# A change to a kernel

A Trainium2 kernel in raw Bass. Each change is traced through the code before it is run; then its result is given, and at the end why.

## The inputs

From the reference program:

~~~python
kernel_name = 'mk_seq_postln_d1_jaxref_r4_5ff36b'
~~~

The reference program's inputs, by name, type and shape:

~~~text
L0_attn_x: float32 [8, 512, 256]
L0_attn_W_disp: float32 [256, 256]
L0_attn_W_val: float32 [256, 256]
L0_attn_rel_pos_emb: float32 [64, 16]
L0_attn_strain_fused_w: float32 [32, 16]
L0_attn_strain_fused_b: float32 [32]
L0_attn_pos_proj_w: float32 [16, 16]
L0_attn_bond_out_w: float32 [1, 16]
L0_attn_damage_out_w: float32 [1, 16]
L0_attn_damage_out_b: float32 [1]
L0_attn_c_proj_w: float32 [256, 256]
L0_ffn_W1: float32 [1024, 256]
L0_ffn_b1: float32 [1024]
L0_ffn_W2: float32 [256, 1024]
L0_ffn_b2: float32 [256]
~~~

## The kernel

This version passes the check below. Parts that the changes do not touch are left out, as marked.

~~~python
import concourse.bass as bass
from concourse import mybir
from concourse.alu_op_type import AluOpType as ALU
from contextlib import ExitStack
ACT = mybir.ActivationFunctionType
AX_X = mybir.AxisListType.X
F32 = mybir.dt.float32
P = 128
B, T, C = 8, 512, 256
NH, HS, BD = 16, 16, 16
W = 64
FF = 4 * C
# ... lines 13 to 15 left out
CC = C // P
TB = T // P
KB = T // W
MS = W // 4
SLOTS = 8
BAND = 2 * W
# ... lines 22 to 27 stand in the diff
def on_vector(w):
    return sum(1 for v in range(w) if v not in POOL_SLOTS)
def on_pool(w):
    return w - on_vector(w)
ND, NP_ = on_vector(W), on_pool(W)
def gelu_groups():
    groups, w = [], 0
    while w < W:
        pair = w not in POOL_SLOTS and w % 4 < 3 and w + 1 not in POOL_SLOTS
# ... lines 37 to 41 left out
def gelus_through(w):
    return sum(1 for first, _ in GELUS if first <= w)
def first_token(w):
    return W - 4 - 4 * (w // 4)
def post_ln_block(nc, xT, x_rows, w_disp, w_valT, relT, strain_wT, strain_b, pos_wT, bond_w, damage_w,
                  damage_b, c_projT, w1T, b1, w2T, b2, out):
    scratch = nc.dram_tensor("band_scratch", (KB, W, NH * BAND), F32, kind="Internal").ap()
    with ExitStack() as ctx:
        def sb(name, *shape):
            return ctx.enter_context(nc.sbuf_tensor(name, list(shape), F32))
        def sem(name):
            return ctx.enter_context(nc.semaphore(name))
        ring = sb("ring", P, SLOTS, HG, T)
        G = sb("G", P, HG, W + T)
        xg = sb("xg", P, CC, T)
        xv = sb("xv", P, CC, W + T)
        lg_sb = sb("lg_sb", P, 2, T)
        L = sb("L", P, TB * HG, 2, W, HPG)
        E_ = sb("E_", P, TB, NH, W)
# ... lines 61 to 63 left out
        o_sb = sb("o_sb", P, 2, C)
        oT_sb = sb("oT_sb", P, 2, CC, P)
        xt = sb("xt", P, TB, C)
        x1T = sb("x1T", P, CC, HALF)
        hT = sb("hT", P, FC, HALF)
        mx = sb("mx", P, TB * NH)
        rden = sb("rden", P, 2, NH)
        stats = sb("stats", P, 2 * TB, 6)
        mv = sb("mv", P, 2 * TB, 2)
        ve = sb("ve", P, 2 * TB)
        rstd = sb("rstd", P, 2 * TB)
        minus_half = sb("minus_half", P, 1)
        Wc = sb("Wc", P, CC, HG, P)
        wv = sb("wv", P, CC, C)
        cp = sb("cp", P, CC, C)
        w1 = sb("w1", P, CC, FF)
        w2 = sb("w2", P, FC, C)
# ... lines 81 to 83 left out
        mask = sb("mask", P, W)
        posb = sb("posb", P, W)
# ... lines 86 to 88 left out
        b2_sb = sb("b2_sb", P, C)
# ... lines 90 to 93 left out
        rel = ring[0:16, 1, 2, 0:W]
        wtmp = hT[:].rearrange("p a b -> p (a b)")
        def ps(name):
            return ctx.enter_context(nc.psum_tensor(name, [P, 512], F32))
        lg_ps = [ps("lg_ps0"), ps("lg_ps1")]
        lt_ps = ps("lt_ps")
# ... lines 100 to 106 stand in the diff
        tern_step, tern_done = sem("tern_step"), sem("tern_done")
        scratch_zero = sem("scratch_zero")
        xg_in, xv_in, xt_in = sem("xg_in"), sem("xv_in"), sem("xt_in")
        g_full, g_evac = sem("g_full"), sem("g_evac")
        diff_dve, diff_pool = sem("diff_dve"), sem("diff_pool")
        gelu_done, slot_used = sem("gelu_done"), sem("slot_used")
        lg_evac = sem("lg_evac")
# ... lines 114 to 120 stand in the diff
        v_full, v_evac = sem("v_full"), sem("v_evac")
        ot_full, ot_evac = sem("ot_full"), sem("ot_evac")
        cp_full, sum_done, stat_done = sem("cp_full"), sem("sum_done"), sem("stat_done")
        aggr_done, ve_done, rstd_done = sem("aggr_done"), sem("ve_done"), sem("rstd_done")
        norm_done = sem("norm_done")
        xt_full, xt_evac, b2_added = sem("xt_full"), sem("xt_evac"), sem("b2_added")
        h_full, h_gelu = sem("h_full"), sem("h_gelu")
        f2_full = sem("f2_full")
        stored = sem("stored")
        def wait(eng, s, n):
# ... lines 131 to 142 stand in the diff
            def load(dst, src, s):
                sp.dma_start(dst, src).then_inc(s, 16)
            load(wd, w_disp.rearrange("(g p) c -> p g c", p=64), loads_a)
            load(xg[:], xT[0].rearrange("(c p) t -> p c t", p=P), xg_in)
            load(rel, relT, loads_a)
            sp.wait_ge(zeros_done, 1)
            for h in range(HPG):
                load(bdiag[16 * h:16 * h + 16, 32 * h:32 * h + 32], strain_wT, loads_a)
                load(ppw[:, h, 0:16], pos_wT, loads_a)
                load(sbias[32 * h:32 * h + 32, :], strain_b.rearrange("(f a) -> f a", a=1), loads_a)
                for kind, src in ((0, bond_w), (1, damage_w)):
                    row = 32 * h + 16 * kind
                    dst = bass.AP(tensor=wlog[:].tensor, offset=row * 128 + 16 * kind + h, ap=[[128, 16], [36, 4], [1, 1]])
                    with nc.allow_non_contiguous_dma(reason="64 weights, once"):
                        load(dst, bass.AP(tensor=src.tensor, offset=0, ap=[[1, 16], [0, 4], [1, 1]]), loads_a)
            load(dbias[:, 0:1], damage_b.partition_broadcast(P), loads_b)
            load(b2_sb[:], b2.partition_broadcast(P), loads_b)
            load(b1_sb[:], b1, loads_b)
            load(wv[:], w_valT.rearrange("(c p) n -> p c n", p=P), loads_b)
            load(cp[:], c_projT.rearrange("(c p) n -> p c n", p=P), loads_b)
            load(w1[:], w1T.rearrange("(c p) n -> p c n", p=P), loads_c)
            load(w2[:], w2T.rearrange("(c p) n -> p c n", p=P), loads_c)
            sp.wait_ge(zeros_done, 2)
            ez = E_[:, :, :, :].rearrange("p a b c -> p (a b c)")
# ... lines 167 to 200 stand in the diff
        def _(act):
            act.wait_ge(loads_b, 80)
            nc.scalar.mul(dbias[:, 1:2], dbias[:, 0:1], 0.5).then_inc(prep_done, 1)
            act.wait_ge(loads_c, 32)
            nc.scalar.activation(wtmp, w1[:].rearrange("p a b -> p (a b)"), ACT.Abs,
                                 accum_out=tern[:, 0:1]).then_inc(tern_sum, 1)
# ... lines 207 to 215 stand in the diff
                        wait(act, diff_pool, NP_ * j + on_pool(w + n))
                        nc.scalar.activation(v, v, ACT.Gelu, bias=posb[:, w:w + 1]).then_inc(gelu_done, 1)
                    else:
# ... lines 219 to 254 stand in the diff
        def strain_operands(w):
            k, lo = W - 1 - w, first_token(w)
            return ring[:, w % SLOTS, :, lo:T], G[:, :, W + lo - k:W + T - k], G[:, :, W + lo:W + T]
        @block.gpsimd
        def _(pool):
            nc.gpsimd.memset(ones[:], 1.0).then_inc(tern_step, 1)
            pool.wait_ge(tern_step, 1)
            nc.gpsimd.affine_select(out=ident[:], in_=ones[:], pattern=[[-1, P]], compare_op=ALU.is_equal, fill=0.0,
                                    base=0, channel_multiplier=1).then_inc(prep_done, 1)
            nc.gpsimd.memset(mask[:], 0.0).then_inc(tern_step, 1)
            pool.wait_ge(tern_step, 2)
            nc.gpsimd.affine_select(out=mask[:], in_=mask[:], pattern=[[1, W]], compare_op=ALU.is_ge, fill=MASKED,
                                    base=1 - W, channel_multiplier=1).then_inc(prep_done, 1)
# ... lines 268 to 312 stand in the diff
            for z in (ring[0:64, 1, 0, 0:P], ring[0:16, 1, 1, 0:P], wlog[:]):
                ins = nc.vector.memset(z, 0.0)
            ins.then_inc(zeros_done, 1)
            nc.vector.memset(E_[:], 0.0).then_inc(zeros_done, 1)
            for z in (G[:, :, 0:W], xv[:, :, 0:W], lg_ps[0][:], lg_ps[1][:]):
                ins = nc.vector.memset(z, 0.0)
            ins.then_inc(zeros_done, 1)
            dve.wait_ge(wc_made, 1)
            for c in range(CC):
                ins = nc.vector.tensor_copy(Wc[:, c, :, :].rearrange("p g n -> p (g n)"), ms_ps[c][:])
            ins.then_inc(wc_made, 1)
            dve.wait_ge(pos_made, 1)
            nc.vector.tensor_scalar(posb[:], lt_ps[:, 0:W], sbias[:, 0:1], None, ALU.add).then_inc(pos_made, 1)
            def ternary():
                def step(ins):
                    steps[0] += 1
                    ins.then_inc(tern_step, 1)
# ... lines 330 to 332 left out
                step(nc.vector.tensor_scalar(tern[:, 2:4], o_ps[:, 0:2], 1.0 / (FF * C), 1e-8, ALU.mult, ALU.max))
                step(nc.vector.reciprocal(tern[:, 4:6], tern[:, 2:4]))
                for n, wt in enumerate((w1, w2)):
                    v = wt[:].rearrange("p a b -> p (a b)")
                    r = wtmp
                    step(nc.vector.tensor_scalar(r, v, tern[:, 4 + n:5 + n], MAGIC, ALU.mult, ALU.add))
                    step(nc.vector.tensor_scalar(r, r, MAGIC, 1.0, ALU.subtract, ALU.min))
                    step(nc.vector.scalar_tensor_tensor(out=r, in0=r, scalar=-1.0, in1=v, op0=ALU.max, op1=ALU.subtract))
                    step(nc.vector.tensor_tensor(v, v, r, ALU.add))
                nc.vector.tensor_copy(tern[:, 6:7], tern[:, 4:5]).then_inc(tern_done, 1)
            def g_copy(j):
                for hg in range(HG):
                    wait(dve, g_full, 4 * j + hg + 1)
                    if hg == 0:
                        wait(dve, diff_pool, NP_ * j)
                        wait(dve, diff_dve, ND * j)
# ... lines 349 to 354 stand in the diff
                                               op1=ALU.subtract).then_inc(diff_dve, 1)
            def logits_out(j, m):
                wait(dve, slot_used, 64 * j + 4 * m + 4)
                wait(dve, lt_full, 16 * j + m - 1)
                nc.vector.tensor_copy(lg_sb[:, m % 2, :], lg_ps[m % 2][:]).then_inc(lg_evac, 1)
            def logits_turned(j, m):
                wait(dve, lt_full, 16 * j + m + 1)
                if m == 0:
                    wait(dve, logit_done, 1 * j)
                nc.vector.tensor_copy(L[:, :, :, 4 * m:4 * m + 4, :].rearrange("p g y w h -> p g y (w h)"),
                                      lt_ps[:].rearrange("p (g y r) -> p g y r", g=TB * HG, y=2)).then_inc(lt_evac, 1)
# ... lines 366 to 489 stand in the diff
            pe.wait_ge(loads_a, 16 * (2 + 5 * HPG))
            pe.wait_ge(zeros_done, 3)
            for c in range(CC):
                for hg in range(HG):
                    ins = nc.tensor.matmul(ms_ps[c][:, hg * P:(hg + 1) * P], wd[:, hg, c * P:(c + 1) * P], bdiag,
                                           start=True, stop=True)
            ins.then_inc(wc_made, 1)
            nc.tensor.matmul(lt_ps[:, 0:W], ppw.rearrange("p h f -> p (h f)"), rel, start=True,
                             stop=True).then_inc(pos_made, 1)
            pe.wait_ge(wc_made, 2)
            def project_g(j, hg):
                if hg == 0:
                    wait(pe, xg_in, 16 * j + 16)
                    wait(pe, pt_evac, 16 * j - 16)
# ... lines 504 to 510 stand in the diff
            def slot_logits(j, w):
                wait(pe, gelu_done, NG * j + gelus_through(w))
                m, s = w // 4, w % 4
                if s == 0:
                    wait(pe, lg_evac, 16 * j + m - 1)
                lo = first_token(w)
                for hg in range(HG):
                    ins = nc.tensor.matmul(lg_ps[m % 2][32 * hg:32 * hg + 32, lo:T], wlog[:, s, :],
                                           ring[:, w % SLOTS, hg, lo:T], start=(s == 0), stop=(s == 3))
                ins.then_inc(slot_used, 1)
            def turn_logits(j, m):
                wait(pe, lg_evac, 16 * j + m + 1)
                wait(pe, lt_evac, 16 * j + m)
                for tb in range(TB):
                    ins = nc.tensor.transpose(lt_ps[:, tb * P:(tb + 1) * P], lg_sb[:, m % 2, tb * P:(tb + 1) * P], ident[:])
# ... lines 526 to 536 stand in the diff
                        ins = nc.tensor.matmul(ms_ps[n % 2][:, i * C:(i + 1) * C], xv[:, c, W * kb:W * kb + P],
# ... lines 538 to 558 stand in the diff
                        ins = nc.tensor.matmul(o_ps[64 * half:64 * half + 64, col:col + VW],
                                               pt_sb[:, n % 2, h, 64 * half:64 * half + 64],
# ... lines 561 to 655 stand in the diff
            for hg in range(HG):
                project_g(0, hg)
            pe.wait_ge(prep_done, 5)
            pe.wait_ge(loads_b, 80)
            batches(pe, body)
def kernel(**inputs):
# ... lines 662 to 689 left out
    result = nc.dram_tensor("out_0", (B, T, C), F32, kind="ExternalOutput").ap()
# ... lines 691 to 693 left out
~~~

## The check

Each version is built for the chip and then run in the instruction-level simulator with its race detector on. The run must end, and the outputs must be finite and agree with the reference within bounds. A version can fail by a data race, a semaphore race, a deadlock, NaN or inf, wrong values, a read of memory that it has not written, or a refusal by the build. The simulator fills memory that was never written with NaN and refuses most reads of bytes that still belong to an earlier tile. The race detector takes semaphore waits and drains, with what follows from them, as order. Queue order serves between TensorE's matmuls and transposes, except in the row-tile case below; on another engine it does not order a compute instruction's write after an earlier compute instruction's read, whatever the distance. It also counts as data races, when nothing orders them, two engines on one PSUM bank and 32-partition quadrant, reads included; two matmuls from different row tiles of one tiling mode into one bank and quadrant; and two Pool instructions in which different Q7 cores both read or both write the same 16 partitions, the cores being counted from each operand's start partition. A wait on an engine's compute instruction covers its earlier compute instructions. Most reads of SBUF or PSUM bytes last written under another tensor's name are refused, padding included.

## Change 1, to the kernel above

~~~diff
--- before.py
+++ after.py
@@ -22,6 +22,11 @@
 VW = HS + 1
 FC = FF // P
 HALF = 2 * P
+LEAD = 6
+TANH, COMBINE, MASK, MAXIMUM, EXP = 5, 7, 9, 10, 15
+VALUES = 8
+BANDS = 21
+TURN0, HIDDEN0, FEED0, TURN1, NEXT_G, HIDDEN1 = 41, 43, 49, 53, 54, 59
 MAGIC = 1.5 * 2.0 ** 23
 MASKED = -1e30
 POOL_SLOTS = frozenset(w for w in range(W) if w % 8 in (2, 4, 7))
@@ -100,7 +105,7 @@
         pt_ps = [ps("pt_ps0"), ps("pt_ps1")]
         o_ps = ps("o_ps")
         ms_ps = [ps("ms_ps0"), ps("ms_ps1")]
-        g_ps = [pt_ps[0], pt_ps[1], o_ps, pt_ps[0]]
+        g_ps = [pt_ps[0], pt_ps[1], o_ps, ms_ps[1]]
         loads_a, loads_b, loads_c = sem("loads_a"), sem("loads_b"), sem("loads_c")
         zeros_done, prep_done = sem("zeros_done"), sem("prep_done")
         wc_made, pos_made, tern_sum, tern_tot = sem("wc_made"), sem("pos_made"), sem("tern_sum"), sem("tern_tot")
@@ -114,7 +119,7 @@
         lt_full, lt_evac = sem("lt_full"), sem("lt_evac")
         tanh_done, logit_done, masked = sem("tanh_done"), sem("logit_done"), sem("masked")
         max_done, sub_done, exp_done = sem("max_done"), sem("sub_done"), sem("exp_done")
-        skew_out = sem("skew_out")
+        skew_out = [sem(f"skew_out{i}") for i in range(TB)]
         band_in = [sem(f"band_in{i}") for i in range(4)]
         pt_full, pt_evac, pv_done = sem("pt_full"), sem("pt_evac"), sem("pv_done")
         den_done, o_norm = sem("den_done"), sem("o_norm")
@@ -131,12 +136,13 @@
             if not isinstance(n, int) or n > 0:
                 eng.wait_ge(s, n)
         def batches(eng, body):
-            body(0, main=True, post=False, ahead=True)
-            body(1, main=True, post=True, ahead=True)
+            body(0, main=True, post=False, late=False, ahead=True)
+            body(1, main=True, post=True, late=False, ahead=True)
             with eng.Fori(2, B - 1) as j:
-                body(j, main=True, post=True, ahead=True)
-            body(B - 1, main=True, post=True, ahead=False)
-            body(B, main=False, post=True, ahead=False)
+                body(j, main=True, post=True, late=True, ahead=True)
+            body(B - 1, main=True, post=True, late=True, ahead=False)
+            body(B, main=False, post=True, late=True, ahead=False)
+            body(B + 1, main=False, post=False, late=True, ahead=False)
         block = ctx.enter_context(nc.Block())
         @block.sync
         def _(sp):
@@ -167,34 +173,37 @@
             zdst = scratch.rearrange("k r n -> (k r) n").rearrange("(a p) n -> p a n", p=P)
             for a in range(2):
                 sp.dma_start(zdst[:, 2 * a:2 * a + 2, :], ez.rearrange("p (a n) -> p a n", a=2)).then_inc(scratch_zero, 16)
-            def body(j, main, post, ahead):
+            def body(j, main, post, late, ahead):
                 if ahead:
                     wait(sp, g_full, 4 * j + 4)
                     load(xg[:], xT[bass.ds(j + 1, 1)].rearrange("a (c p) t -> p (a c) t", p=P), xg_in)
-                if not post:
+                if not (post or late):
                     sp.wait_ge(scratch_zero, 32)
                 if post:
                     wait(sp, v_full, 4 * j - 4)
                     load(xv[:, :, W:W + T], xT[bass.ds(j - 1, 1)].rearrange("a (c p) t -> p (a c) t", p=P), xv_in)
+                if late:
+                    wait(sp, norm_done, 8 * j - 8)
+                    load(out[bass.ds(j - 2, 1)].rearrange("a (n p) c -> p (a n) c", p=P), xt[:], stored)
+                if post:
                     wait(sp, stored, 16 * j - 16)
                     load(xt[:], x_rows[bass.ds(j - 1, 1)].rearrange("a (n p) c -> p (a n) c", p=P), xt_in)
-                    wait(sp, exp_done, 1 * j)
                     wait(sp, pv_done, 16 * j - 16)
                     for tb in range(TB):
+                        wait(sp, exp_done, 4 * j - 4 + tb + 1)
                         for half in range(2):
                             src = E_[64 * half:64 * half + 64, tb, :, :]
                             dst = bass.AP(tensor=scratch.tensor, offset=(2 * tb + half) * W * NH * BAND + 1,
                                           ap=[[NH * BAND + 1, W], [BAND, NH], [1, W]])
-                            sp.dma_start(dst, src).then_inc(skew_out, 16)
-                    wait(sp, skew_out, 128 * j)
+                            sp.dma_start(dst, src).then_inc(skew_out[tb], 16)
                     for n in range(TB * HG):
                         tb, hg = n // HG, n % HG
+                        if hg == 0:
+                            wait(sp, skew_out[tb], 32 * j)
                         wait(sp, pt_full, 16 * j - 16 + max(n - 3, 0))
                         src = scratch[2 * tb:2 * tb + 2, :, hg * HPG * BAND:(hg + 1) * HPG * BAND]
                         load(band[:, n % 4, :, :].rearrange("p h n -> p (h n)"),
                              src.rearrange("k r n -> (k r) n"), band_in[n % 4])
-                    wait(sp, norm_done, 8 * j)
-                    load(out[bass.ds(j - 1, 1)].rearrange("a (n p) c -> p (a n) c", p=P), xt[:], stored)
             batches(sp, body)
             sp.wait_ge(stored, 16 * B)
         @block.scalar
@@ -207,9 +216,9 @@
             act.wait_ge(tern_sum, 1)
             nc.scalar.activation(wtmp, w2[:].rearrange("p a b -> p (a b)"), ACT.Abs,
                                  accum_out=tern[:, 1:2]).then_inc(tern_sum, 1)
-            def gelus(j, first, last):
+            def gelu(j, step):
                 for w, n in GELUS:
-                    if not first <= w < last:
+                    if w != step:
                         continue
                     v = ring[:, w % SLOTS:w % SLOTS + n, :, first_token(w):T].rearrange("p s g t -> p (s g) t")
                     if w in POOL_SLOTS:
@@ -219,36 +228,34 @@
                         wait(act, diff_dve, ND * j + on_vector(w + n))
                         nc.scalar.activation(v, v, ACT.Gelu).then_inc(gelu_done, 1)
             def hidden_gelu(j, n):
-                wait(act, h_full, 8 * j - 8 + n + 1)
-                if n >= 4:
-                    wait(act, f2_full, 4 * j - 4 + 2)
-                elif n == 0:
-                    wait(act, f2_full, 4 * j - 4)
+                wait(act, h_full, 8 * j + n + 1)
+                if n == 4:
+                    wait(act, f2_full, 4 * j + 2)
+                if n == 0:
+                    wait(act, f2_full, 4 * j)
                 for i in range(2):
                     f = 2 * (n % 4) + i
-                    ins = nc.scalar.activation(hT[:, f, :], ms_ps[(n + 1 + n // 4) % 2][:, i * HALF:(i + 1) * HALF],
+                    ins = nc.scalar.activation(hT[:, f, :], ms_ps[(n + 1) % 2][:, i * HALF:(i + 1) * HALF],
                                                ACT.Gelu, bias=b1_sb[:, f:f + 1])
                 ins.then_inc(h_gelu, 1)
-            def body(j, main, post, ahead):
-                for m in range(MS):
-                    if post and m == 2:
+            def body(j, main, post, late, ahead):
+                for step in range(W):
+                    if main:
+                        gelu(j, step)
+                    if post and step == TANH:
                         wait(act, lt_evac, 16 * j)
                         nc.scalar.activation(L[:, :, 1, :, :], L[:, :, 1, :, :], ACT.Tanh,
                                              bias=dbias[:, 1:2], scale=0.5).then_inc(tanh_done, 1)
-                    if post and m == 4:
+                    if post and step == EXP:
                         wait(act, sub_done, 1 * j)
-                        e = E_[:].rearrange("p a b c -> p (a b c)")
-                        nc.scalar.activation(e, e, ACT.Exp).then_inc(exp_done, 1)
-                    if main:
-                        gelus(j, 4 * m, 4 * m + 2)
-                    if post and m in (12, 14):
-                        hidden_gelu(j, 2 * m - 24)
-                        hidden_gelu(j, 2 * m - 23)
-                    if main:
-                        gelus(j, 4 * m + 2, 4 * m + 4)
-                    if post and m in (12, 14):
-                        hidden_gelu(j, 2 * m - 22)
-                        hidden_gelu(j, 2 * m - 21)
+                        for tb in range(TB):
+                            e = E_[:, tb, :, :].rearrange("p b c -> p (b c)")
+                            nc.scalar.activation(e, e, ACT.Exp).then_inc(exp_done, 1)
+                    for n in range(4):
+                        if post and step == HIDDEN0 + 1 + n + n // 2:
+                            hidden_gelu(j - 1, n)
+                        if post and step == HIDDEN1 + 1 + n:
+                            hidden_gelu(j - 1, 4 + n)
             act.wait_ge(prep_done, 5)
             act.wait_ge(pos_made, 2)
             batches(act, body)
@@ -268,45 +275,45 @@
             nc.gpsimd.memset(minus_half[:], -0.5).then_inc(prep_done, 1)
             nc.gpsimd.memset(V1[:, :, :, HS:VW], 1.0).then_inc(prep_done, 1)
             pool.wait_ge(prep_done, 5)
-            def strains(j, m):
-                for w in range(4 * m, 4 * m + 4):
-                    if w in POOL_SLOTS:
-                        wait(pool, g_evac, 4 * j + 4)
-                        wait(pool, slot_used, 64 * j + w - SLOTS + 1)
-                        out_w, past, now = strain_operands(w)
-                        nc.gpsimd.tensor_tensor(out_w, past, now, ALU.subtract).then_inc(diff_pool, 1)
+            def strain(j, w):
+                if w in POOL_SLOTS:
+                    wait(pool, g_evac, 4 * j + 4)
+                    wait(pool, slot_used, 64 * j + w - SLOTS + 1)
+                    out_w, past, now = strain_operands(w)
+                    nc.gpsimd.tensor_tensor(out_w, past, now, ALU.subtract).then_inc(diff_pool, 1)
             def rstd_of(j, n):
-                wait(pool, ve_done, 8 * j - 8 + n + 1)
+                wait(pool, ve_done, 8 * j + n + 1)
                 nc.gpsimd.tensor_tensor(rstd[:, n:n + 1], ve[:, n:n + 1], minus_half[:], ALU.pow).then_inc(rstd_done, 1)
             def add_b2(j, half):
-                wait(pool, xt_full, 2 * j - 2 + half + 1)
+                wait(pool, xt_full, 2 * j + half + 1)
                 for n in range(2):
                     ins = nc.gpsimd.tensor_tensor(xt[:, 2 * half + n, :], xt[:, 2 * half + n, :], b2_sb[:], ALU.add)
                 ins.then_inc(b2_added, 1)
-            def body(j, main, post, ahead):
-                for m in range(MS):
-                    if post and m == 3:
+            def body(j, main, post, late, ahead):
+                for step in range(W):
+                    if main and step < W - LEAD:
+                        strain(j, step + LEAD)
+                    if ahead and step >= W - LEAD:
+                        strain(j + 1, step + LEAD - W)
+                    if late and step in (3, 4):
+                        rstd_of(j - 2, 3 + step)
+                    if post and step == MASK:
                         wait(pool, logit_done, 1 * j)
                         nc.gpsimd.tensor_tensor(E_[:, 0, :, :], E_[:, 0, :, :],
                                                 mask[:].unsqueeze(1).to_broadcast([P, NH, W]),
                                                 ALU.add).then_inc(masked, 1)
-                    if post and 9 <= m < 13:
-                        rstd_of(j, m - 9)
-                    if post and m == 12:
-                        add_b2(j, 0)
-                    if post and m == 14:
-                        rstd_of(j, 4)
-                        rstd_of(j, 5)
-                        add_b2(j, 1)
-                    if main and m < MS - 1:
-                        strains(j, m + 1)
-                    if ahead and m == MS - 1:
-                        strains(j + 1, 0)
-                    if post and m == MS - 1:
-                        rstd_of(j, 6)
-                        rstd_of(j, 7)
+                    for tb in range(TB):
+                        if post and step == BANDS + 12 + 5 * tb:
+                            rstd_of(j - 1, tb)
+                    if post and step in (FEED0 + 4, FEED0 + 5):
+                        rstd_of(j - 1, step - FEED0)
+                    if post and step == TURN0 + 3:
+                        add_b2(j - 1, 0)
+                    if post and step == TURN1 + 3:
+                        add_b2(j - 1, 1)
             pool.wait_ge(pos_made, 2)
-            strains(0, 0)
+            for w in range(LEAD):
+                strain(0, w)
             batches(pool, body)
         @block.vector
         def _(dve):
@@ -349,6 +356,8 @@
                     nc.vector.tensor_copy(G[:, hg, W:W + T], g_ps[hg][:]).then_inc(g_evac, 1)
                 wait(dve, g_evac, 4 * j + 4)
             def strain(j, w):
+                if w in POOL_SLOTS:
+                    return
                 wait(dve, slot_used, 64 * j + w - SLOTS + 1)
                 out_w, past, now = strain_operands(w)
                 nc.vector.scalar_tensor_tensor(out=out_w, in0=past, scalar=posb[:, w:w + 1], in1=now, op0=ALU.add,
@@ -366,124 +375,128 @@
             e_rows = E_[:].rearrange("p a b c -> p (a b) c")
             def combine(j):
                 wait(dve, tanh_done, 1 * j)
-                wait(dve, skew_out, 128 * j - 128)
+                for tb in range(TB):
+                    wait(dve, skew_out[tb], 32 * j - 32)
                 for h in range(HPG):
                     ins = nc.vector.scalar_tensor_tensor(
                         out=E_[:].rearrange("p a (g h) w -> p (a g) h w", h=HPG)[:, :, h, :], in0=L[:, :, 1, :, h],
                         scalar=-5.0, in1=L[:, :, 0, :, h], op0=ALU.mult, op1=ALU.add)
                 ins.then_inc(logit_done, 1)
-            def less_maximum(j):
+            def maximum(j):
                 wait(dve, masked, 1 * j)
                 nc.vector.tensor_reduce(mx[:], e_rows, AX_X, ALU.max).then_inc(max_done, 1)
+            def less_maximum(j):
                 wait(dve, max_done, 1 * j)
                 nc.vector.tensor_tensor(e_rows, e_rows, mx[:].unsqueeze(2).to_broadcast([P, TB * NH, W]),
                                         ALU.subtract).then_inc(sub_done, 1)
             def values_out(j, n):
-                wait(dve, v_full, 4 * j - 4 + n + 1)
+                wait(dve, v_full, 4 * j + n + 1)
                 nc.vector.tensor_copy(V1[:, 2 * n:2 * n + 2, :, 0:HS].rearrange("p k h d -> p (k h) d"),
                                       ms_ps[n % 2][:].rearrange("p (k d) -> p k d", d=HS)).then_inc(v_evac, 1)
             def band_turned(j, n):
-                wait(dve, pt_full, 16 * j - 16 + n + 1)
-                wait(dve, pv_done, 16 * j - 16 + max(n - 1, 0))
+                wait(dve, pt_full, 16 * j + n + 1)
+                wait(dve, pv_done, 16 * j + max(n - 1, 0))
                 nc.vector.tensor_copy(pt_sb[:, n % 2, :, :].rearrange("p h t -> p (h t)"),
                                       pt_ps[n % 2][:]).then_inc(pt_evac, 1)
             def attention_out(j, tb):
                 o = o_ps[:, 0:NH * VW].rearrange("p (h d) -> p h d", d=VW)
-                wait(dve, pv_done, 16 * j - 16 + 4 * tb + 4)
+                wait(dve, pv_done, 16 * j + 4 * tb + 4)
                 nc.vector.reciprocal(rden[:, tb % 2, :], o[:, :, HS]).then_inc(den_done, 1)
-                wait(dve, den_done, 4 * j - 4 + tb + 1)
-                wait(dve, ot_full, 4 * j - 4 + max(tb - 1, 0))
+                wait(dve, den_done, 4 * j + tb + 1)
+                wait(dve, ot_full, 4 * j + max(tb - 1, 0))
                 nc.vector.tensor_tensor(o_sb[:, tb % 2, :].rearrange("p (h d) -> p h d", d=HS), o[:, :, 0:HS],
                                         rden[:, tb % 2, :].unsqueeze(2).to_broadcast([P, NH, HS]),
                                         ALU.mult).then_inc(o_norm, 1)
             def attention_turned(j, tb):
-                wait(dve, ot_full, 4 * j - 4 + tb + 1)
-                wait(dve, cp_full, 4 * j - 4 + max(tb - 1, 0))
+                wait(dve, ot_full, 4 * j + tb + 1)
+                wait(dve, cp_full, 4 * j + max(tb - 1, 0))
                 nc.vector.tensor_copy(oT_sb[:, tb % 2, :, :].rearrange("p c t -> p (c t)"),
                                       ms_ps[0][:, 0:CC * P]).then_inc(ot_evac, 1)
-            def sum_and_stats(j, n, product, arrived, value):
+            def sum_and_stats(j, n, arrived, value):
                 row = xt[:, n % TB, :]
+                product = ms_ps[1 if n < TB else (n + 1) % 2][:, 0:C]
                 wait(dve, arrived, value)
                 nc.vector.tensor_tensor(row, product, row, ALU.add).then_inc(sum_done, 1)
-                wait(dve, sum_done, 8 * j - 8 + n + 1)
+                wait(dve, sum_done, 8 * j + n + 1)
                 nc.vector.bn_stats(stats[:, n, :], row).then_inc(stat_done, 1)
                 dve.wait_ge(zeros_done, 3)
-                wait(dve, stat_done, 8 * j - 8 + n + 1)
+                wait(dve, stat_done, 8 * j + n + 1)
                 nc.vector.bn_aggr(mv[:, n, :], stats[:, n, :]).then_inc(aggr_done, 1)
-                wait(dve, aggr_done, 8 * j - 8 + n + 1)
+                wait(dve, aggr_done, 8 * j + n + 1)
                 nc.vector.tensor_scalar(ve[:, n:n + 1], mv[:, n, 1:2], EPS, None, ALU.add).then_inc(ve_done, 1)
             def normalise(j, n):
-                wait(dve, rstd_done, 8 * j - 8 + n + 1)
+                wait(dve, rstd_done, 8 * j + n + 1)
                 nc.vector.tensor_scalar(xt[:, n % TB, :], xt[:, n % TB, :], mv[:, n, 0:1], rstd[:, n:n + 1],
                                         ALU.subtract, ALU.mult).then_inc(norm_done, 1)
             def tokens_turned(j, half):
-                wait(dve, xt_full, 2 * j - 2 + half + 1)
+                wait(dve, xt_full, 2 * j + half + 1)
                 if half:
-                    wait(dve, h_full, 8 * j - 8 + 4)
+                    wait(dve, h_full, 8 * j + 4)
+                else:
+                    wait(dve, h_full, 8 * j)
                 nc.vector.tensor_copy(x1T[:].rearrange("p c (n t) -> p n c t", n=2),
-                                      ms_ps[half][:].rearrange("p (n c t) -> p n c t", n=2, c=CC)).then_inc(xt_evac, 1)
-            def body(j, main, post, ahead):
-                for m in range(MS):
-                    if post and m == 0:
+                                      ms_ps[0][:].rearrange("p (n c t) -> p n c t", n=2, c=CC)).then_inc(xt_evac, 1)
+            def body(j, main, post, late, ahead):
+                for step in range(W):
+                    m = step // 4
+                    if ahead and step == W - LEAD:
+                        g_copy(j + 1)
+                    if post and step == 0:
                         logits_out(j - 1, MS - 1)
-                        logits_turned(j - 1, MS - 2)
-                    if post and m == 1:
+                    if main and step % 4 == 0 and m:
+                        logits_out(j, m - 1)
+                    if post and step == COMBINE:
+                        combine(j)
+                    if post and step == 3:
                         logits_turned(j - 1, MS - 1)
-                    if post and m == 2:
-                        combine(j)
-                    if main and m >= 1:
-                        logits_out(j, m - 1)
-                    if main and m >= 2:
-                        logits_turned(j, m - 2)
-                    if post and m == 3:
+                    if main and step % 4 == 3 and m:
+                        logits_turned(j, m - 1)
+                    for n in range(4):
+                        if post and step == VALUES + 2 + 2 * n:
+                            values_out(j - 1, n)
+                    for tb in range(TB):
+                        at = step - BANDS - 5 * tb
+                        if post and 1 <= at < 5:
+                            band_turned(j - 1, 4 * tb + at - 1)
+                        if post and at == 6:
+                            attention_out(j - 1, tb)
+                        if post and at == 8:
+                            attention_turned(j - 1, tb)
+                    if post and step == TURN0 + 1:
+                        tokens_turned(j - 1, 0)
+                    if post and step == TURN1 + 1:
+                        tokens_turned(j - 1, 1)
+                    if main and step < W - LEAD:
+                        strain(j, step + LEAD)
+                    if ahead and step >= W - LEAD:
+                        strain(j + 1, step + LEAD - W)
+                    if post and step == MAXIMUM:
+                        maximum(j)
+                    if post and step == MAXIMUM + 2:
                         less_maximum(j)
-                    if post and m in (4, 5):
-                        values_out(j, 2 * (m - 4))
-                        values_out(j, 2 * (m - 4) + 1)
-                    if ahead and m == MS - 1:
-                        g_copy(j + 1)
-                    todo = [w for w in range(4 * m + 4, 4 * m + 8) if w % W not in POOL_SLOTS]
-                    for i in range(4):
-                        if post and 7 <= m < 11:
-                            band_turned(j, 4 * (m - 7) + i)
-                        if i < len(todo):
-                            w = todo[i]
-                            if main and m < MS - 1:
-                                strain(j, w)
-                            if ahead and m == MS - 1:
-                                strain(j + 1, w - W)
-                        if post and 8 <= m < 12 and i == 1:
-                            attention_turned(j, m - 8)
-                        if post and 8 <= m < 12 and i == 3:
+                    for tb in range(TB):
+                        at = step - BANDS - 5 * tb
+                        if post and at == 11:
                             wait(dve, xt_in, 16 * j)
-                            sum_and_stats(j, m - 8, ms_ps[1][:, 0:C], cp_full, 4 * j - 4 + m - 8 + 1)
-                        if post and 9 <= m < 13 and i == 0:
-                            normalise(j, m - 9)
-                    if post and 7 <= m < 11:
-                        attention_out(j, m - 7)
-                    if post and m == 11:
-                        tokens_turned(j, 0)
-                    if post and m == 13:
+                            sum_and_stats(j - 1, tb, cp_full, 4 * j - 4 + tb + 1)
+                        if post and at == 14:
+                            normalise(j - 1, tb)
+                    if post and step in (FEED0 + 2, FEED0 + 3):
                         wait(dve, b2_added, 2 * j - 1)
-                        sum_and_stats(j, 4, ms_ps[1][:, 0:C], f2_full, 4 * j - 4 + 1)
-                        sum_and_stats(j, 5, ms_ps[0][:, 0:C], f2_full, 4 * j - 4 + 2)
-                        tokens_turned(j, 1)
-                    if post and m == 14:
-                        normalise(j, 4)
-                        normalise(j, 5)
-                    if post and m == 15:
-                        wait(dve, b2_added, 2 * j)
-                        sum_and_stats(j, 6, ms_ps[0][:, 0:C], f2_full, 4 * j - 4 + 3)
-                        sum_and_stats(j, 7, ms_ps[1][:, 0:C], f2_full, 4 * j - 4 + 4)
-                        normalise(j, 6)
-                        normalise(j, 7)
-                    if not post and m == 6:
+                        sum_and_stats(j - 1, step - FEED0 + 2, f2_full, 4 * j - 4 + step - FEED0 - 1)
+                    if post and step in (FEED0 + 6, FEED0 + 7):
+                        normalise(j - 1, step - FEED0 - 2)
+                    if late and step in (1, 2):
+                        wait(dve, b2_added, 2 * j - 2)
+                        sum_and_stats(j - 2, 5 + step, f2_full, 4 * j - 8 + 2 + step)
+                    if late and step in (4, 5):
+                        normalise(j - 2, 2 + step)
+                    if not (post or late) and step == 24:
                         ternary()
                         dve.wait_ge(scratch_zero, 32)
             g_copy(0)
-            for w in range(4):
-                if w not in POOL_SLOTS:
-                    strain(0, w)
+            for w in range(LEAD):
+                strain(0, w)
             batches(dve, body)
         @block.tensor
         def _(pe):
@@ -504,7 +517,7 @@
                 if hg == 2:
                     wait(pe, o_norm, 4 * j - 4)
                 if hg == 3:
-                    wait(pe, g_evac, 4 * j + 1)
+                    wait(pe, sum_done, 8 * j - 8 - 3)
                 for c in range(CC):
                     ins = nc.tensor.matmul(g_ps[hg][:], Wc[:, c, hg, :], xg[:, c, :], start=(c == 0), stop=(c == CC - 1))
                 ins.then_inc(g_full, 1)
@@ -526,11 +539,11 @@
                 ins.then_inc(lt_full, 1)
             def values(j, n):
                 if n == 0:
-                    wait(pe, xv_in, 16 * j)
+                    wait(pe, xv_in, 16 * j + 16)
                 if n < 2:
-                    wait(pe, sum_done, 8 * j - 8)
+                    wait(pe, sum_done, 8 * j)
                 else:
-                    wait(pe, v_evac, 4 * j - 4 + n - 1)
+                    wait(pe, v_evac, 4 * j + n - 1)
                 for i in range(2):
                     kb = 2 * n + i
                     for c in range(CC):
@@ -538,21 +551,21 @@
                                                wv[:, c, :], start=(c == 0), stop=(c == CC - 1))
                 ins.then_inc(v_full, 1)
             def turn_band(j, n, main):
-                wait(pe, band_in[n % 4], 64 * j - 64 + 16 * (n // 4) + 16)
+                wait(pe, band_in[n % 4], 64 * j + 16 * (n // 4) + 16)
                 if n < 2:
-                    wait(pe, g_evac, 4 * j + 4 * main)
+                    wait(pe, g_evac, 4 * j + 4 + 4 * main)
                 else:
-                    wait(pe, pt_evac, 16 * j - 16 + n - 1)
+                    wait(pe, pt_evac, 16 * j + n - 1)
                 for h in range(HPG):
                     ins = nc.tensor.transpose(pt_ps[n % 2][:, h * P:(h + 1) * P], band[:, n % 4, h, :], ident[:])
                 ins.then_inc(pt_full, 1)
             def weigh_values(j, n):
                 tb, hg = n // HG, n % HG
-                wait(pe, pt_evac, 16 * j - 16 + n + 1)
+                wait(pe, pt_evac, 16 * j + n + 1)
                 if n == 0:
-                    wait(pe, v_evac, 4 * j)
+                    wait(pe, v_evac, 4 * j + 4)
                 if hg == 0:
-                    wait(pe, o_norm, 4 * j - 4 + tb)
+                    wait(pe, o_norm, 4 * j + tb)
                 for h in range(HPG):
                     for half in range(2):
                         col = (hg * HPG + h) * VW
@@ -561,95 +574,94 @@
                                                V1[:, 2 * tb + half, hg * HPG + h, :], start=True, stop=True)
                 ins.then_inc(pv_done, 1)
             def turn_attention(j, tb):
-                wait(pe, o_norm, 4 * j - 4 + tb + 1)
+                wait(pe, o_norm, 4 * j + tb + 1)
                 if tb == 0:
-                    wait(pe, v_evac, 4 * j)
+                    wait(pe, v_evac, 4 * j + 4)
                 for c in range(CC):
                     ins = nc.tensor.transpose(ms_ps[0][:, c * P:(c + 1) * P], o_sb[:, tb % 2, c * P:(c + 1) * P], ident[:])
                 ins.then_inc(ot_full, 1)
             def project_attention(j, tb):
-                wait(pe, ot_evac, 4 * j - 4 + tb + 1)
-                wait(pe, sum_done, 8 * j - 8 + tb)
+                wait(pe, ot_evac, 4 * j + tb + 1)
+                wait(pe, sum_done, 8 * j + tb)
                 for c in range(CC):
                     ins = nc.tensor.matmul(ms_ps[1][:, 0:C], oT_sb[:, tb % 2, c, :], cp[:, c, :],
                                            start=(c == 0), stop=(c == CC - 1))
                 ins.then_inc(cp_full, 1)
             def turn_tokens(j, half):
-                wait(pe, norm_done, 8 * j - 8 + 2 * half + 2)
+                wait(pe, norm_done, 8 * j + 2 * half + 2)
                 if half == 0:
-                    wait(pe, ot_evac, 4 * j)
+                    wait(pe, ot_evac, 4 * j + 4)
                 else:
-                    wait(pe, sum_done, 8 * j - 8 + 5)
+                    wait(pe, sum_done, 8 * j + 6)
                 for n in range(2):
                     for c in range(CC):
-                        ins = nc.tensor.transpose(ms_ps[half][:, (n * CC + c) * P:(n * CC + c + 1) * P],
+                        ins = nc.tensor.transpose(ms_ps[0][:, (n * CC + c) * P:(n * CC + c + 1) * P],
                                                   xt[:, 2 * half + n, c * P:(c + 1) * P], ident[:])
                 ins.then_inc(xt_full, 1)
-            def hidden(j, n):
-                if n in (0, 4):
-                    wait(pe, xt_evac, 2 * j - 2 + n // 4 + 1)
-                    wait(pe, sum_done, 8 * j - 8 + (4 if n == 0 else 6))
+            def hidden(j, n, ahead=False):
+                if n % 4 == 0:
+                    wait(pe, xt_evac, 2 * j + n // 4 + 1)
+                    wait(pe, sum_done, 8 * j + (4 if n == 0 else 6))
+                if n == 4 and ahead:
+                    wait(pe, g_evac, 4 * j + 12)
                 if n % 4 >= 2:
-                    wait(pe, h_gelu, 8 * j - 8 + n - 1)
+                    wait(pe, h_gelu, 8 * j + n - 1)
                 for i in range(2):
                     f = 2 * (n % 4) + i
                     for c in range(CC):
-                        ins = nc.tensor.matmul(ms_ps[(n + 1 + n // 4) % 2][:, i * HALF:(i + 1) * HALF],
+                        ins = nc.tensor.matmul(ms_ps[(n + 1) % 2][:, i * HALF:(i + 1) * HALF],
                                                w1[:, c, f * P:(f + 1) * P], x1T[:, c, :],
                                                start=(c == 0), stop=(c == CC - 1))
                 ins.then_inc(h_full, 1)
             def feed_out(j, n):
-                wait(pe, h_gelu, 8 * j - 8 + 4 * (n // 2) + 4)
-                bank = (1, 0, 0, 1)[n]
+                wait(pe, h_gelu, 8 * j + 4 * (n // 2) + 4)
                 for f in range(FC):
-                    ins = nc.tensor.matmul(ms_ps[bank][:, 0:C], hT[:, f, (n % 2) * P:(n % 2 + 1) * P], w2[:, f, :],
+                    ins = nc.tensor.matmul(ms_ps[(n + 1) % 2][:, 0:C], hT[:, f, (n % 2) * P:(n % 2 + 1) * P], w2[:, f, :],
                                            start=(f == 0), stop=(f == FC - 1))
                 ins.then_inc(f2_full, 1)
-            def body(j, main, post, ahead):
-                for m in range(MS):
-                    for s in range(4):
-                        if post and 7 <= m < 11:
-                            turn_band(j, 4 * (m - 7) + s, main)
-                        if main:
-                            slot_logits(j, 4 * m + s)
-                        if s == 1 and post and m == 0:
-                            turn_logits(j - 1, MS - 1)
-                        if s == 1 and main and m >= 1:
-                            turn_logits(j, m - 1)
-                        if post and m in (4, 5) and s in (1, 3):
-                            values(j, 2 * (m - 4) + s // 2)
-                        if post and 7 <= m < 11:
-                            weigh_values(j, 4 * (m - 7) + s)
-                        if post and 8 <= m < 12 and s == 0:
-                            turn_attention(j, m - 8)
-                        if post and 8 <= m < 12 and s == 1:
-                            project_attention(j, m - 8)
-                        if post and m == 11 and s == 3:
-                            turn_tokens(j, 0)
-                        if post and m == 12 and s in (0, 2):
-                            hidden(j, s)
-                            hidden(j, s + 1)
-                        if post and m == 13 and s in (0, 1):
-                            feed_out(j, s)
-                        if post and m == 13 and s == 2:
-                            turn_tokens(j, 1)
-                        if post and m == 13 and s == 3:
-                            hidden(j, 4)
-                            hidden(j, 5)
-                        if post and m == 14 and s == 1:
-                            hidden(j, 6)
-                            hidden(j, 7)
-                        if post and m == 14 and s == 3:
-                            feed_out(j, 2)
-                        if post and m == 15 and s == 1:
-                            feed_out(j, 3)
-                        if ahead and m == 14 and s < 3:
-                            project_g(j + 1, s)
-                        if ahead and m == 15 and s == 0:
-                            project_g(j + 1, 3)
-                    if not post and m == 13:
+            def body(j, main, post, late, ahead):
+                for step in range(W):
+                    for tb in range(TB):
+                        at = step - BANDS - 5 * tb
+                        if post and 0 <= at < 4:
+                            turn_band(j - 1, 4 * tb + at, main)
+                    if main:
+                        slot_logits(j, step)
+                    if post and step == 1:
+                        turn_logits(j - 1, MS - 1)
+                    if main and step % 4 == 1 and step > 4:
+                        turn_logits(j, step // 4 - 1)
+                    for n in range(4):
+                        if post and step == VALUES + 2 * n:
+                            values(j - 1, n)
+                    for tb in range(TB):
+                        at = step - BANDS - 5 * tb
+                        if post and 2 <= at < 6:
+                            weigh_values(j - 1, 4 * tb + at - 2)
+                        if post and at == 7:
+                            turn_attention(j - 1, tb)
+                        if post and at == 9:
+                            project_attention(j - 1, tb)
+                    if post and step == TURN0:
+                        turn_tokens(j - 1, 0)
+                    for n in range(4):
+                        if post and step == HIDDEN0 + n + n // 2:
+                            hidden(j - 1, n)
+                        if post and step == HIDDEN1 + n:
+                            hidden(j - 1, 4 + n, ahead)
+                        if ahead and step == NEXT_G + n:
+                            project_g(j + 1, n)
+                    if post and step in (FEED0, FEED0 + 1):
+                        feed_out(j - 1, step - FEED0)
+                    if post and step == TURN1:
+                        turn_tokens(j - 1, 1)
+                    if post and step == W - 1:
+                        feed_out(j - 1, 2)
+                    if late and step == 0:
+                        feed_out(j - 2, 3)
+                    if not (post or late) and step == 52:
                         pe.wait_ge(tern_done, 1)
-                    if not post and m == 3:
+                    if not (post or late) and step == 12:
                         pe.wait_ge(g_evac, HG)
                         pe.wait_ge(tern_sum, 2)
                         nc.tensor.matmul(o_ps[:, 0:2], ones[:], tern[:, 0:2], start=True, stop=True).then_inc(tern_tot, 1)
~~~

### Trace

1. The diff, in order.
- Constants: adds `LEAD` 6, `VALUES` 8, `BANDS` 21, `TURN0` 41, `HIDDEN0` 43, `FEED0` 49, `TURN1` 53, `NEXT_G` 54, `HIDDEN1` 59 and the softmax steps.
- `g_ps[3]` moves from `pt_ps[0]` to `ms_ps[1]`.
- `skew_out` becomes four semaphores.
- `batches` gains `late` and a body `B + 1`.
- SP: the store of `out[j-2]` moves to the front, skew DMAs wait on `exp_done` per `tb`, and band loads wait on `skew_out[tb]`.
- ACT: per-step gelus, `Exp` in four parts, and hidden banks `(n + 1) % 2`.
- Pool: per-step strains with lead 6, and `rstd_of`, `add_b2` and the mask at new steps.
- DVE: the same re-timing, with `tokens_turned` always on `ms_ps[0]`.
- PE: the same re-timing. The helpers now take the batch index itself, called with `j - 1`; the last feed-outs spill into the next body.

2. `g_ps[3] = ms_ps[1]`. Can `project_g(j+1, 3)` at step 57 overwrite a product still being read? It waits `sum_done` for 8(j+1)-8-3 = 8(j-1)+5, so sums 0 to 4 of batch j-1 are done. Sum 4 reads `ms_ps[1]`, filled by `feed_out(j-1, 0)` at step 49. `hidden(j-1, 4)` at step 59 writes that bank again after `wait(pe, g_evac, 4 * j + 12)`, which is 4j+8 with the passed index and so the end of `g_copy(j+1)`. In body 0 no hidden runs, and `values(0, 1)` writes the bank in body 1. By then PE has waited on `gelu_done` for batch 1, which follows strains issued after `wait(dve, g_evac, 4 * j + 4)`. Closed.

3. `skew_out[tb]`: two DMAs of 16 per batch make 32. `combine(j)` waits 32j-32 and the band loads wait 32j; for j=1 these are 0 and 32. Each `tb` writes only the scratch blocks 2tb and 2tb+1: the last element of a block is 1 + 63*2049 + 15*128 + 63 = 131071, inside 64*2048 = 131072. The band load for `tb` reads exactly those two blocks. `exp_done` now counts 4 per batch and is waited at 4j-4+tb+1. Closed.

4. `late` store: `norm_done` 8j-8 covers batch j-2, and `stored` 16j-16 precedes the reload of `xt`. Bodies 2 to 9 give 8 stores, matching `16 * B`. Closed.

5. Ring with lead 6: DVE at step w-6 issues `strain(w)`, which waits `slot_used` w-7, that is PE step w-8. Slot 63 at step 57 needs PE step 55. A paired gelu at w needs strain w+1, issued at step w-5. `g_copy(j+1)` at step 58 needs `project_g(j+1, 3)` at PE step 57, and `turn_logits(j, 13)` in front of that needs `logits_out(j, 13)` at DVE step 56. No cycle.

6. Softmax chain in body 1: `turn_logits(0, 15)` at PE step 1, `logits_turned(0, 15)` at DVE step 3, tanh at ACT 5, `combine` at DVE 7 before `logits_turned(1, 0)`, mask at Pool 9, maximum at DVE 10, subtraction at DVE 12, `Exp` at ACT 15. Each wait names an earlier step. Values at PE 8, 10, 12, 14 and `values_out` at DVE 10, 12, 14, 16: `values(0, 2)` at 12 waits `v_evac` 1, which comes at 10. Closed.

7. Attention, with `at = step - 21 - 5 * tb`. For tb 0, 1, 2, 3 the base steps are 21, 26, 31, 36.
- `turn_band`: 21-24, 26-29, 31-34, 36-39.
- `band_turned`, one later: 22-25, ..., 37-40.
- `weigh_values`: 23-26, ..., 38-41.
- `attention_out` (at 6): 27, 32, 37, 42.
- `turn_attention` (at 7): 28, 33, 38, 43.
- `attention_turned` (at 8): 29, 34, 39, 44.
- `project_attention` (at 9): 30, 35, 40, 45.
- `sum_and_stats` (at 11): 32, 37, 42, 47.
- `normalise` (at 14): 35, 40, 45, 50.

Inside the chain, `weigh_values(0, 4)` at 28 waits `o_norm` 1 from DVE 27, and `band_turned(n)` waits for the weighing two bands back. These close.

8. Does `TURN0` = 41 fit that table? PE runs `turn_tokens(j - 1, 0)` at step 41. It first does `wait(pe, norm_done, 8 * j + 2 * half + 2)`, which for body 1 (passed index 0) is 2: the normalisations at DVE 35 and 40, so this can be met. Next, for half 0, comes `wait(pe, ot_evac, 4 * j + 4)`, which is 4.

9. Who raises `ot_evac` to 4? Only `attention_turned` increments it, once per `tb`: 1, 2, 3 at DVE steps 29, 34, 39, and 4 at DVE step 44. That fourth one starts with `wait(dve, ot_full, 4 * j + tb + 1)`, which is 4. `ot_full` is incremented only by `turn_attention`, and `turn_attention(0, 3)` stands at PE step 36+7 = 43, behind step 41 in PE's own stream. PE therefore stops at step 41 with `ot_evac` at 3, waiting for an increment that depends on its later instruction.

10. Could a prior batch supply the missing count? In body 1 the post batch is 0, the first, so the count starts at 0. Could the order inside a step help? No: 41 and 43 are different passes of `for step in range(W)`. A wait on the tensor queue blocks what follows it; the Trainium skill's account of TensorE reordering is only the pull-ahead of weight loads, with MATMULs in program order. Transposes are MATMULs, and the wait itself is a separate `wait_ge` in the stream. The cycle is certain.

11. Neighbouring places with the same displacement: `hidden(0, 0)` at PE step 43 waits `sum_done` 4. The sum for tb 3 is at DVE 47 and needs `project_attention(0, 3)` at PE 45, a second cycle behind the first. `feed_out(0, 0)` at 49 waits for the hidden gelus and would close on its own. The chain's tail simply ends after the steps placed for its consumers.

12. Is anything met earlier? Body 0 contains no post work: it holds main work, the ternary pass at DVE step 24 (PE's `tern` matmul is at step 12) and `ahead` work such as `project_g(1, ·)` at 54 to 57. `tern_done` is waited at step 52, ahead of the `o_ps` write at 56, and steps 2 and 5 cover the rest. Before step 41 of body 1, steps 3, 6 and 7 leave no unordered pair. `values(0, 0)` and `values(0, 1)` follow the `g_evac` chain; `turn_attention(0, 0)` waits `v_evac` 4 before it writes `ms_ps[0]`.

13. Weighing: bank and scratch ordering close; the schedule does not. The first fault met, on every schedule, is PE in body 1 at step 41 waiting for `ot_evac` 4 while `turn_attention(0, 3)` sits at step 43. The `hidden` wait ranks second and is never reached. The forecast is a deadlock: PE halts, then DVE at `attention_turned(0, 3)` or an earlier wait on `slot_used`, and the others follow.

Verdict before the run: it deadlocks (chance of passing: 2 in 100).

### Result

The version deadlocked.

~~~text
DeadlockException: Deadlock detected!
simulate(): machine quiescent with 55 timeline(s) still parked — deadlock:
  core 0 I-1180: parked on SemWait { wait: SyncWait { sync_type: semaphore, id: 151, ant_name: Some("ve_done"), wait_mode: sem_ge_imm, wait_value: Some(3), wait_reg: None }, receive_overhead_ns: 35 }
  core 0 I-1961: parked on SemWait { wait: SyncWait { sync_type: semaphore, id: 154, ant_name: Some("xt_full"), wait_mode: sem_ge_imm, wait_value: Some(1), wait_reg: None }, receive_overhead_ns: 7 }
  core 0 I-4336: parked on SemWait { wait: SyncWait { sync_type: semaphore, id: 146, ant_name: Some("ot_evac"), wait_mode: sem_ge_imm, wait_value: Some(4), wait_reg: None }, receive_overhead_ns: 29 }
[cut]
~~~

## Trying a fix

Step 9 found it: I-4336 parks on `ot_evac` 4, I-1961 on `xt_full` 1 and I-1180 on `ve_done` 3; the list is cut. Starting `BANDS` two steps earlier puts `turn_attention(0, 3)` at 41 and `project_attention(0, 3)` at 43, which also cures step 11's cycle.

~~~diff
--- before.py
+++ after.py
@@ -26,5 +26,5 @@
 TANH, COMBINE, MASK, MAXIMUM, EXP = 5, 7, 9, 10, 15
 VALUES = 8
-BANDS = 21
+BANDS = 19
 TURN0, HIDDEN0, FEED0, TURN1, NEXT_G, HIDDEN1 = 41, 43, 49, 53, 54, 59
 MAGIC = 1.5 * 2.0 ** 23
~~~

At PE steps 41 and 43 the attention calls stand before `turn_tokens` and `hidden`. On DVE, `attention_turned` at 42 precedes `tokens_turned`, and the fourth sum at 45 needs only ring slots through 43. `Exp` at 15 and the last `values_out` at 16 still precede their consumers. No bank, count or buffer changes. The remaining risk is a fault in the late feed-forward or cross-batch part, which the first run never reached; a pass is likely. Chance of passing: 85 in 100.

The patched version passed the check.

The pass confirms that `BANDS` = 19 cures the deadlock, and step 11's cycle with it; the patched version was not run on a chip. No wait is added; of the change's re-timing only the steps counted from `BANDS` move again, two earlier. It gives up slack: the first `turn_band` stands 4 steps after `Exp` instead of 6. PE still waits in step 41 for DVE step 42, and in 43 for DVE step 45. Under the check no other place needs mending.

## Why change 1 failed

The rule comes from the code: a wait on an in-order stream cannot be met by an increment that depends on a later instruction of that stream. The kernel before the change kept it by placement: `turn_attention(j, 3)` stood at m 11, s 0 and `turn_tokens(j, 0)` at m 11, s 3. A chip would hang too. The Trainium skill's page on debugging hangs names unsatisfiable semaphore waits as a cause.

The trace in hindsight. The forecast of a deadlock was right, and by the reported cause. Step 9 decided it, with steps 7 and 8 supplying the positions.

Step 13 is false in "then DVE at `attention_turned(0, 3)` or an earlier wait on `slot_used`". DVE stops at step 42 in `tokens_turned`. Slot 47 is a Pool slot, so DVE's last strain before that is `strain(1, 46)` at step 40; its `slot_used` wait needs 64 + 39 = 103, and PE has given 106.

The second cycle of step 11 was never reached. In the patched version the sum for tb 3 stands at DVE step 45 and its product at PE step 43, in front of `hidden(0, 0)` in that step. The pass also bears out, under the check, the bank and scratch orderings of steps 2 and 3, which the first run left unsettled.

To carry over. When a schedule is rewritten with step constants, tabulate for each engine the step of every producer and consumer, the last block of the preceding chain included, and check that no wait stands before an instruction of its own stream that its increment depends on.
